# A change to a kernel

A Trainium2 kernel in raw Bass. Each change is traced through the code before it is run; then its result is given, and at the end why.

## The inputs

From the reference program:

~~~python
kernel_name = 'mk_gnn_ffn_d2_gnn_r16_4bb171'
~~~

The reference program's inputs, by name, type and shape:

~~~text
x: float32 [6250, 256]
src: int32 [100000]
dst: int32 [100000]
edge_attr_4: float32 [100000, 4]
edge_weight: float32 [100000]
L0_gnn_W1: float32 [256, 512]
L0_gnn_b1: float32 [512]
L0_gnn_W2: float32 [512, 256]
L0_gnn_b2: float32 [256]
L0_ffn_router_w: float32 [8, 256]
L0_ffn_w1: float32 [8, 256, 256]
L0_ffn_b1: float32 [8, 256]
L0_ffn_w2: float32 [8, 256, 256]
L0_ffn_b2: float32 [8, 256]
L1_gnn_mlp_w: float32 [5, 512, 256]
L1_gnn_mlp_b: float32 [5, 256]
L1_gnn_ew1: float32 [5, 1, 128]
L1_gnn_ew2: float32 [5, 3, 128]
L1_gnn_bn_g: float32 [5, 256]
L1_gnn_bn_b: float32 [5, 256]
L1_ffn_W_gat: float32 [256, 16]
L1_ffn_att_src: float32 [4, 4]
L1_ffn_att_dst: float32 [4, 4]
L1_ffn_b_gat: float32 [16]
L1_ffn_ln_gamma: float32 [16]
L1_ffn_ln_beta: float32 [16]
L1_ffn_W1: float32 [4, 256, 512]
L1_ffn_b1: float32 [4, 512]
L1_ffn_W2: float32 [4, 512, 256]
L1_ffn_b2: float32 [4, 256]
L1_ffn_edge_index: int32 [2, 65536]
~~~

## The kernel

This version passes the check below. Parts that the changes do not touch are left out, as marked.

~~~python
from contextlib import ExitStack
import concourse.bass as bass
from concourse import mybir
F32 = mybir.dt.float32
I32 = mybir.dt.int32
BF16 = mybir.dt.bfloat16
F16 = mybir.dt.float16
ALU = mybir.AluOpType
ACT = mybir.ActivationFunctionType
AX = mybir.AxisListType
ds = bass.ds
P = 128
N, D = 6250, 256
NT = -(-N // P)
NP = NT * P
FB = D // P
# ... lines 17 to 27 left out
U = 4
S = 4
SU = S * U
AHEAD = SU - U
# ... lines 32 to 39 left out
START = 1
TW = D + 4
# ... lines 42 to 45 left out
def chunks_of(edges):
    most = (edges + NT * (P - 1)) // P
    return -(-most // SU) * SU
# ... lines 49 to 56 left out
HW_N = 16
HCODES = HW_N * P
HEAVY = HW_N * E1 // NT // P * P
LIGHT = E1 - HEAVY
LQ = -(-(-(-LIGHT // P) + 1) // SU) * SU
HQ = HEAVY // P + 1
NQ = LQ + HQ
LP = -(-(LQ + NT - 1) // SU) * SU
HP = -(-(HEAVY // P + NT - 1) // SU) * SU
NPR = LP + HP
assert NQ % SU == 0 and LP == LQ + NT - 1
# ... lines 68 to 74 left out
def pairs_before(l):
    return sum(pairs_in(n) for n in range(l))
# ... lines 77 to 81 left out
    def __call__(self, ins, wait=True):
# ... lines 83 to 93 left out
    def sb(self, name, shape, dt=F32):
        return self.ctx.enter_context(self.nc.sbuf_tensor(f"{self.name}_{name}", shape, dt))[:]
# ... lines 96 to 104 left out
class Sort:
    def __init__(self, sp, sh, T, nchunks, key, rec, row, cw, one, cuts=(), keys=NT, win=None):
        parts, self.one, self.keys = P, one, keys
        self.sh, self.parts, self.T, self.nchunks = sh, parts, T, nchunks
# ... lines 109 to 120 left out
        self.after = sp.sb("after", [keys, nchunks])
        self.sums = sp.ps("sums", [P, 512])
        self.earlier, self.all = self.sums[:, 0:keys], self.sums[:, P:P + keys]
# ... lines 124 to 130 left out
    def dve(self, nc, dve):
        sh, parts = self.sh, self.parts
# ... lines 133 to 140 left out
        before, keys = link.n, self.keys
        def counted(w, j):
            dve.wait_ge(self.link, START + before + w - 1)
            nc.vector.tensor_scalar(self.mask[j], self.by, sh.wincol[0:parts, ds(w, 1)], 0.0, ALU.is_equal, ALU.add,
                                    accum_out=self.count[:, ds(w, 1)]).then_inc(self.link, 1)
# ... lines 146 to 168 left out
        sh = self.sh
# ... lines 170 to 178 left out
    def _place(self, nc, dve, link, t0, t1, more):
        sh, parts, n_t, before = self.sh, self.parts, t1 - t0, link.n
# ... lines 181 to 183 left out
        def placed(w, n):
            done = before + w * per
            for j in range(n):
                dve.wait_ge(self.link, START + done - n + 1 + j)
                nc.vector.tensor_scalar(mask[j], win, sh.wincol[0:parts, ds(w + j, 1)], None,
                                        ALU.is_equal).then_inc(self.link, 1)
            for j in range(n):
                dve.wait_ge(self.link, START + done + 1 + j)
                hold(dve)
                nc.vector.tensor_tensor_scan(rank[j], self.one.to_broadcast([parts, n_t]),
                                             mask[j], self.start[0:parts, ds(w + j, 1)], ALU.mult,
# ... lines 195 to 199 left out
            for j in range(n if more else 0):
                dve.wait_ge(self.link, START + done + n + j + 1)
                hold(dve)
                nc.vector.tensor_copy(self.start[0:parts, ds(w + j, 1)],
# ... lines 204 to 220 left out
        sh, parts = self.sh, self.parts
# ... lines 222 to 226 left out
        sh = self.sh
# ... lines 228 to 235 left out
class PackedSort(Sort):
# ... lines 237 to 253 left out
        self.total, self.before = sp.sb("total", [P, 1]), self.sums[:, 3 * P:3 * P + 1]
        self.at, self.over = sp.sb("at", [P, HW_N]), sp.sb("over", [P, HW_N])
        self.totalled, self.ranked = sp.sem("totalled"), sp.sem("ranked")
    def _mark(self, nc, dve, link):
        sh, row = self.sh, slice(PAIR_ROW, PAIR_ROW + 1)
        (away, cand), (rank, other) = self.mask, self.rank
        numbers = sh.wincol[:, 0:NT]
        for h in range(2):
            link(nc.vector.tensor_copy(self.twice[:, h * NT:(h + 1) * NT], sh.src_count))
# ... lines 263 to 269 left out
        link(nc.vector.tensor_reduce(sh.first, self.within, AX.X, ALU.min))
        link(nc.vector.tensor_scalar(sh.first, sh.first, 1000.0, None, ALU.add))
        link(nc.vector.tensor_scalar(self.at, sh.wincol[:, 0:HW_N], sh.first[:, 0:1], None, ALU.add))
# ... lines 273 to 276 left out
        link(nc.vector.tensor_scalar(away, rank, sh.first[:, 0:1], None, ALU.subtract))
# ... lines 278 to 293 left out
    def _tables(self, nc, dve, link):
        sh, keys, row = self.sh, self.keys, slice(PAIR_ROW, PAIR_ROW + 1)
# ... lines 296 to 323 left out
        for lo, hi, first in ((0, LP, 0), (LP, NPR, NT)):
            link(nc.vector.tensor_scalar(self.pair_w[:, lo:hi], self.wide[:, lo:hi], -float(first), float(NT - 1),
# ... lines 326 to 336 left out
        link(nc.vector.tensor_scalar(self.slots, self.work, SU - 1, None, ALU.bitwise_and))
# ... lines 338 to 344 left out
        nc.tensor.matmul(self.before, self.sh.below, self.total, start=True, stop=True).then_inc(self.ranked, 1)
        super().pe(nc, pe)
    def _tables_pe(self, nc, pe):
        sh, keys = self.sh, self.keys
# ... lines 349 to 363 left out
    def __init__(self, sp, T, row, rec, table, last_lanes=P):
# ... lines 365 to 381 left out
def windows_of(nc, engine, cw, chunk, n):
    loads = [nc.values_load_multi_w_load_instructions(
        cw[0:1, ds(chunk + k, 4)], engines=[engine], min_val=0, max_val=NT - 1,
# ... lines 385 to 387 left out
def numbers_of(nc, engine, table, at, n, high):
    return nc.values_load_multi_w_load_instructions(
        table[0:1, ds(at, n)], engines=[engine], min_val=0, max_val=high,
        skip_runtime_bounds_check_because="PackedSort makes it from counts of windows and chunks")[1]
class Gather:
    def __init__(self, sp, nchunks, nodes, table, width, place=True):
        self.nodes, self.table, self.width = nodes, table, width
        self.turns = nchunks // SU
        self.rows = [sp.sb(f"rows{s}", [P, U, width]) for s in range(S)] if place else None
        self.here = [sp.sem(f"here{s}", pool_dma=True) for s in range(S)]
        self.used = sp.sem("used")
    def fetch(self, nc, it, s, first):
        for u in range(U):
            c = first + s * U + u
# ... lines 402 to 404 left out
    def pool_set(self, nc, pool, it, s):
        pool.wait_ge(self.used, START + it * SU + s * U)
        hold(pool)
        self.fetch(nc, it, s, it * SU)
class Aggregate:
    def __init__(self, sp, sh, g, edges, cw, agg, agge=None, place=True, by=None):
        self.by = by
        self.sh, self.g, self.edges, self.cw, self.agg, self.agge = sh, g, edges, cw, agg, agge
# ... lines 413 to 415 left out
        self.bank = [sp.ps(f"bank{u}", [P, 512]) for u in range(U)]
        self.added = [sp.sem(f"added{u}") for u in range(U)]
        if agge is not None:
            self.edge_added = sp.sem("edge_added")
    def dve(self, nc, dve, it0, edge_terms, more_turns=0, more=None):
        turns = self.turns
        def turn(i, last):
            for s in range(S):
                if s + 1 < S:
                    self._matrices(nc, dve, it0 + i, i, s + 1, edge_terms)
                elif not last:
                    self._matrices(nc, dve, it0 + i + 1, i + 1, 0, edge_terms)
                self._sums(nc, dve, it0 + i, i, s, edge_terms)
        self._matrices(nc, dve, it0, 0, 0, edge_terms)
        if more_turns:
            for i in range(0, more_turns):
                turn(i, False)
                more(i)
        for i in range(more_turns, turns - 1):
            turn(i, False)
        turn(turns - 1, True)
    def _matrices(self, nc, dve, it, i, s, edge_terms):
        dve.wait_ge(self.g.used, START + it * SU + s * U)
        hold(dve)
        for u in range(U):
            c = i * SU + s * U + u
            place, weight = self.edges[:, ds(c, 1), 1], self.edges[:, ds(c, 1), 2]
            ins = nc.vector.tensor_scalar(self.hot[s][:, u, :], self.sh.iota, place, weight, ALU.is_equal, ALU.mult)
        ins.then_inc(self.hot_ready, 1)
    def _sums(self, nc, dve, it, i, s, edge_terms):
        for u, w in enumerate(windows_of(nc, mybir.EngineType.DVE, self.cw, i * SU + s * U, U)):
# ... lines 447 to 458 stand in the diff
        for u in range(U):
            pe.wait_ge(self.added[u], START + it * S + s)
            for f in range(FB):
                ins = nc.tensor.matmul(self.bank[u][:, f * P:(f + 1) * P], self.g.rows[s][:, u, f * P:(f + 1) * P],
                                       self.hot[s][:, u, :], start=True, stop=True)
            ins.then_inc(self.g.used, 1)
class FromList(Gather):
    def __init__(self, sp, nchunks, nodes, table, width):
        super().__init__(sp, nchunks, nodes, table, width, place=False)
        self.ready = [sp.sem(f"ready{s}") for s in range(S)]
    def pool_set(self, nc, pool, it, s, first):
        pool.wait_ge(self.ready[s], START + it + 1)
        hold(pool)
        self.fetch(nc, it, s, first)
class PairAggregate(Aggregate):
    HALVES = 2
    def __init__(self, sp, sh, g, sort_tables, agg, agge, place, weight, listed, by, flat):
        rows = sort_tables[PAIR_ROW:PAIR_ROW + 1, :].bitcast(I32)
        super().__init__(sp, sh, g, None, rows[:, 0:NPR], agg, agge, place=False, by=by)
        self.flat, self.listed = flat, listed
        self.slots, self.land = rows[:, PAIR_SLOT:PAIR_SLOT + NPR], rows[:, PAIR_LAND:PAIR_LAND + NPR // U]
        self.free = rows[:, PAIR_FREE:PAIR_FREE + NQ // U]
# ... lines 481 to 501 stand in the diff
        dve.wait_ge(self.g.used, START + pairs_before(l) + i * SU + s * U)
        hold(dve)
        if edge_terms:
            windows = windows_of(nc, mybir.EngineType.DVE, self.cw, i * SU + s * U, U)
        for u in range(U):
            c = i * SU + s * U + u
            place, weight = self.place[:, ds(c, 1)], self.weight[:, ds(c, 1)]
            if edge_terms:
                ins = nc.vector.scalar_tensor_tensor(self.hot[s][:, u, :], self.sh.iota, place,
                                                     self.by[:, ds(windows[u] * P, P)], ALU.is_equal, ALU.mult,
                                                     accum_out=weight)
            else:
# ... lines 514 to 531 stand in the diff
                                       start=True, stop=True)
            ins.then_inc(self.g.used, 1)
    def act(self, nc, act, l, edge_terms, zero, before_set):
        for i in range(0, self.turns_in(l)):
            it = pairs_before(l) // SU + i
# ... lines 537 to 548 stand in the diff
                    for u, slot in enumerate(slots):
                        nc.scalar.activation(attr[:, u, :], self.raw.rearrange("p t w -> p (t w)")[
                            :, ds(slot * RC + 2, 4)], ACT.Identity, bias=zero[:, 0:1],
                                             scale=near[:, u, D:D + 1]).then_inc(self.attr_made, 1)
    def sp(self, nc, sp, l, edge_terms):
        turns, turn0 = chunks_in(l) // SU, chunks_before(l) // SU
        def relay(i, s):
            sp.wait_ge(self.g.here[s], (turn0 + i) * (16 * U) + 16 * U)
            hold(sp)
            if edge_terms:
                sp.wait_ge(self.raw_here[s], i * 16 + 16)
                hold(sp)
            nc.sync.sem_inc(self.landed, 1)
        def give(i, s, done):
            sp.wait_ge(self.copied, done + (START + pairs_before(l)))
            hold(sp)
            if edge_terms:
# ... lines 566 to 568 left out
            if edge_terms:
                sp.dma_start(self.raw[:, s * U:(s + 1) * U, :],
                             self.listed[:, ds(i * SU + s * U, U), :]).then_inc(self.raw_here[s], 16)
# ... lines 572 to 582 left out
class Blocks:
    RING = 3
    def __init__(self, sp, sh, rows, take, table):
        tables = rows[PAIR_ROW:PAIR_ROW + 1, :].bitcast(I32)
        self.sh, self.table = sh, table
        self.windows, self.end = tables[:, LP:NPR], tables[:, PAIR_END:PAIR_END + NT]
        self.source, self.cell = take(P, HP), take(P, HP)
        self.codes = take(P, HCODES // 2).bitcast(F16)
        self.src_hot = [take(P, P // 2).bitcast(BF16) for _ in range(self.RING)]
        self.cell_hot = [take(P, HCODES // 2).bitcast(BF16) for _ in range(self.RING)]
        self.kept = [take(P, HCODES // 2).bitcast(F16) for _ in range(2)]
        self.zero = take(P, 1)
        self.bank = sp.ps("bank", [P, 2 * HCODES])
# ... lines 596 to 598 left out
    def half(self, j):
        return self.bank[:, j * HCODES:(j + 1) * HCODES]
# ... lines 601 to 616 left out
    def pe(self, nc, pe):
        for n in range(0, HP, 4):
            for k, w in enumerate(windows_of(nc, mybir.EngineType.PE, self.windows, n, 4)):
# ... lines 620 to 623 left out
                for b in range(0, HCODES, 512):
                    ins = nc.tensor.matmul(self.bank[:, ds((w & 1) * HCODES + b, 512)], self.src_hot[j],
# ... lines 626 to 628 left out
    def act(self, nc, act):
        act.wait_ge(self.zeroed, START + 1)
        act.wait_ge(self.ready, START + 1)
        for w in range(NT):
# ... lines 633 to 641 left out
            nc.scalar.copy(self.kept[w % 2], self.half(w % 2)).then_inc(self.taken, 1)
# ... lines 643 to 652 left out
class Dense:
    SPAN = 3
# ... lines 655 to 658 left out
    SETS = (LP // SU - FIRST) * S
    def __init__(self, sp, sh, rows, table, blocks, banks):
        tables = rows[PAIR_ROW:PAIR_ROW + 1, :].bitcast(I32)
        self.sh, self.table, self.blocks, self.bank = sh, table, blocks, banks
        self.at = tables[:, PAIR_HEAVY:PAIR_HEAVY + HW_N]
        flat = sh.h.rearrange("p f n -> p (f n)")
        words, slot = HW_N * 3 * D // 2, self.SPAN * HCODES // 2
        self.thirds = flat[:, 0:words].bitcast(BF16).rearrange("p (k q d) -> p k q d", k=HW_N, q=3)
        self.slot = [flat[:, words + j * slot:words + (j + 1) * slot].bitcast(F16).rearrange(
            "p (w c) -> p w c", w=self.SPAN) for j in range(2)]
        at = words + 2 * slot - HW_N * D
        self.fresh = flat[:, at:at + HW_N * D].rearrange("p (k d) -> p k d", k=HW_N)
# ... lines 671 to 682 left out
    def load_table(self, nc, act, l):
        for k0 in range(0, HW_N, 4):
            windows = numbers_of(nc, mybir.EngineType.Activation, self.at, k0, 4, NT - 1)
            for k, w in enumerate(windows):
                act.dma_start(self.fresh[:, k0 + k, :],
                              self.table[ds(w * P, P), 0:D]).then_inc(self.fresh_here, 16)
    def load_blocks(self, nc, act, l, g):
        n = self.width(g)
        act.dma_start(self.slot[g % 2][:, 0:n, :],
# ... lines 692 to 707 left out
    def pe(self, nc, pe, l, i, s):
# ... lines 709 to 711 left out
        for u, q in self.of_set(k):
            g, f = divmod(u, FB)
            n, bank = self.width(g), self.bank[u % len(self.bank)]
            if q == 0:
                pe.wait_ge(self.split, START + l * S)
                pe.wait_ge(self.here[g % 2], (d * len(range(g % 2, self.GROUPS, 2)) + g // 2 + 1) * 16)
                pe.wait_ge(self.joined, START + d * self.UNITS + max(0, u - len(self.bank) + 1))
            per = HW_N // self.QUARTERS
            for w in range(q * per, (q + 1) * per):
                for third in range(3):
                    ins = nc.tensor.matmul(bank[:, 0:n * P].rearrange("p (w c) -> p w c", w=n),
                                           self.thirds[:, w, third, f * P:(f + 1) * P],
                                           self.slot[g % 2][:, 0:n, w * P:(w + 1) * P],
                                           start=(w == 0 and third == 0), stop=(w == HW_N - 1 and third == 2))
            if q == self.QUARTERS - 1:
                ins.then_inc(self.summed, 1)
    def dve(self, nc, dve, l, i, s, settled):
# ... lines 729 to 742 left out
        for u in units:
            g, f = divmod(u, FB)
            n, at = self.width(g) * P, g * self.SPAN * P
            bank = self.bank[u % len(self.bank)][:, 0:n]
            dve.wait_ge(self.summed, START + d * self.UNITS + u + 1)
            nc.vector.tensor_tensor(bank, bank, self.sh.dinv_row[:, at:at + n], ALU.mult).then_inc(self.scaled, 1)
            dve.wait_ge(self.scaled, START + d * self.UNITS + u + 1)
            to = self.sh.agg[:, f, at:at + n]
            nc.vector.tensor_tensor(to, to, bank, ALU.add).then_inc(self.joined, 1)
            dve.wait_ge(self.joined, START + d * self.UNITS + u + 1)
def group_rows(table, g):
    return table[ds(g * GW, GW), :].rearrange("(t p) d -> p t d", p=P)
class Ffn:
    def __init__(self, sp, sh, tok, E, HB, w1, b1, w2, b2, func, share, base, out):
        self.sh, self.tok, self.E, self.HB, self.func, self.share = sh, tok, E, HB, func, share
# ... lines 758 to 782 left out
    def sp(self, nc, sp):
# ... lines 784 to 795 left out
        whole, rest = rows // P, rows % P
        at = (NG - 1) * GW
        sp.dma_start(self.out[at:at + whole * P, :].rearrange("(t p) d -> p t d", p=P),
                     self.acc[:, 0:whole, :]).then_inc(self.stored, 16)
        if rest:
            sp.dma_start(self.out[at + whole * P:at + rows, :], self.acc[0:rest, whole, :]).then_inc(self.stored, 16)
        sp.wait_ge(self.stored, START + NG * 16 + (16 if rest else 0))
    def pe(self, nc, pe):
        E, HB = self.E, self.HB
        def up(g, e):
            pe.wait_ge(self.loaded[e], self.OTHER if e else self.FIRST)
            for b in range(HB):
                j = b % 2
                pe.wait_ge(self.act_done[j], START + (g * E + e) * (HB // 2) + b // 2)
                for m in range(2):
                    for f in range(FB):
                        ins = nc.tensor.matmul(self.pre[j][:, m, 0:HW], self.w1[:, e, f, b * P:(b + 1) * P],
                                               self.tok[:, f, ds(g * GW + m * HW, HW)], start=(f == 0),
# ... lines 814 to 845 left out
    def dve(self, nc, dve):
# ... lines 847 to 849 left out
        for g in range(0, NG):
            dve.wait_ge(self.base_here, (g + 1) * 16)
            for e in range(E):
                for s in range(GT):
                    j = s % 4
                    n = len(range(j, GT, 4))
                    share = self.share[:, ds(g * GT + s, 1), e]
# ... lines 857 to 864 left out
class LastFfn:
    def __init__(self, sp, sh, tok, HB, w1, b1, w2, b2, share, base, out, parts, take):
        self.tok, self.HB, self.d, self.share, self.base, self.out = tok, HB, (w1, b1, w2, b2), share, base, out
        self.parts = parts
        tiles = [take(P, GT, D) for _ in range(7)] + [sp.sb("tile", [P, GT, D])]
# ... lines 870 to 885 left out
    def sp(self, nc, sp):
        rows = self.out.shape[0] - (NG - 1) * GW
        whole, rest = rows // P, rows % P
# ... lines 889 to 902 left out
        j, at = (NG - 1) % 2, (NG - 1) * GW
        sp.wait_ge(self.y_used, START + NG * GT)
        sp.dma_start(self.out[at:at + whole * P, :].rearrange("(t p) d -> p t d", p=P),
                     self.acc[j][:, 0:whole, :]).then_inc(self.stored[j], 16)
        if rest:
            sp.dma_start(self.out[at + whole * P:at + rows, :],
                         self.acc[j][0:rest, whole, :]).then_inc(self.stored[j], 16)
# ... lines 910 to 973 left out
class Norm:
    def __init__(self, sp, sh, src, normed=None, both=None, tok=None, head=None, head_out=None, add=None,
                 summed=None, depth=2):
        self.sh, self.src, self.normed, self.both, self.tok = sh, src, normed, both, tok
        self.head, self.head_out, self.add, self.summed = head, head_out, add, summed
# ... lines 979 to 989 left out
        if tok is not None:
            self.slot = sp.sb("slot", [P, GT, D])
            self.copied = [sp.sem(f"copied{j}") for j in range(2)]
            self.slotted = sp.sem("slotted")
        if head is not None:
            self.M = head_out.shape[2]
            self.prod = sp.ps("prod", [P, 512])
            self.head_done, self.head_used = sp.sem("head_done"), sp.sem("head_used")
        if add is not None:
            self.raw = sp.sb("raw", [P, FB, GW])
            self.applied = sp.sem("applied")
            self.added = [sp.sem(f"added{j}") for j in range(2)]
# ... lines 1002 to 1007 left out
    def sp(self, nc, sp):
# ... lines 1009 to 1017 left out
        def store(g, j):
            if self.summed is not None:
                sp.wait_ge(self.added[0], START + (g + 1) * 4)
                hold(sp)
                sp.wait_ge(self.added[1], START + (g + 1) * 3)
# ... lines 1023 to 1040 left out
    def dve(self, nc, dve):
        def group(g, j, i, last):
# ... lines 1043 to 1045 left out
            if self.add is not None:
                for t in range(GT):
                    dve.wait_ge(self.add_turned, START + g * GT + t + 1)
                    nc.vector.tensor_tensor(x[:, t, :], x[:, t, :], self.turn[t % 2][:, 0:D],
                                            ALU.add).then_inc(self.added[t % 2], 1)
                dve.wait_ge(self.added[0], START + (g + 1) * 4)
                dve.wait_ge(self.added[1], START + (g + 1) * 3)
# ... lines 1053 to 1075 left out
            if self.head is not None:
                dve.wait_ge(self.head_done, START + (g + 1) * GT)
                nc.vector.tensor_copy(self.head_out[:, ds(g * GT, GT), :],
                                      self.prod[:, 0:GT * 64].rearrange("p (t m) -> p t m", t=GT)[:, :, 0:self.M]
                                      ).then_inc(self.head_used, 1)
        self.groups(dve, group)
    def pe(self, nc, pe):
        if self.add is None and self.tok is None:
            return
        for g in range(0, NG):
            if self.add is not None:
                pe.wait_ge(self.applied, START + g + 1)
                for t in range(GT):
                    j = t % 2
                    pe.wait_ge(self.added[j], START + g * (4 - j) + t // 2)
# ... lines 1091 to 1094 left out
            def head(t):
# ... lines 1096 to 1098 left out
                for f in range(FB):
                    ins = nc.tensor.matmul(self.prod[:, t * 64:t * 64 + self.M], self.slot[:, t, f * P:(f + 1) * P],
                                           self.head[:, f, :], start=(f == 0), stop=(f == FB - 1))
                ins.then_inc(self.head_done, 1)
            for t in range(GT):
                j = t % 2
                pe.wait_ge(self.xn_done, START + g * GT + t + 1)
                pe.wait_ge(self.copied[j], START + g * (4 - j) + t // 2)
# ... lines 1107 to 1114 left out
    def act(self, nc, act):
        for g in range(0, NG):
            if self.add is not None:
                act.wait_ge(self.add_turned, START + g * GT)
                for f in range(FB):
                    ins = nc.scalar.activation(self.raw[:, f, :], self.add[:, f, ds(g * GW, GW)], ACT.Identity,
# ... lines 1121 to 1124 left out
            for t in range(GT if self.tok is not None else 0):
                j = t % 2
                act.wait_ge(self.turned, START + g * GT + t + 1)
                if self.head is not None:
                    act.wait_ge(self.head_done, START + g * GT)
                    nc.scalar.copy(self.slot[:, t, :], self.turn[2 + j][:, 0:D]).then_inc(self.slotted, 1)
                nc.scalar.copy(self.tok[:, :, ds((g * GT + t) * P, P)],
                               self.turn[2 + j][:, 0:D].rearrange("p (f n) -> p f n", f=FB)).then_inc(self.copied[j], 1)
class Degree:
    COLS = 16
    def __init__(self, sp, sh, win, place, out, wincol, iota):
        self.sh, self.win, self.place, self.out = sh, win, place, out
        self.wincol, self.iota = wincol, iota
# ... lines 1138 to 1142 left out
        bank = sp.ps("bank", [P, 512])
# ... lines 1144 to 1163 left out
        sh = self.sh
# ... lines 1165 to 1190 left out
class Layers:
# ... lines 1192 to 1197 left out
        self.sh, self.scat, self.d, self.table = sh, scat, (mlp_w, mlp_b, ew1, ew2, bn_g, bn_b), table
# ... lines 1199 to 1262 left out
    def act(self, nc, act):
        sh = self.sh
# ... lines 1265 to 1280 left out
        for l in range(LAYERS):
# ... lines 1282 to 1293 left out
            for b in range(U):
                act.wait_ge(self.a.added[b], START + pairs_before(l + 1) // U)
# ... lines 1296 to 1307 left out
        at = PART_D + NORM_D + BUILD_D
        self.scat.pool(nc, pool, at, at + FIRST_D)
        at = at + FIRST_D
# ... lines 1311 to 1320 left out
    def pe(self, nc, pe):
        sh = self.sh
        nc.tensor.sem_inc(self.g.used, AHEAD)
# ... lines 1324 to 1361 left out
        for l in range(LAYERS):
# ... lines 1363 to 1373 left out
            if l == 0:
# ... lines 1375 to 1377 left out
                for b in range(U):
                    pe.wait_ge(self.a.added[b], START + NPR // U)
                for m in range(self.TILES):
                    edge(m)
    def dve(self, nc, dve):
        sh = self.sh
# ... lines 1384 to 1418 left out
        def after_set(l, i, s):
            def settled():
                dve.wait_ge(self.a.added[U - 1], START + pairs_before(l) // U + i * S + s + 1)
# ... lines 1422 to 1433 left out
        for l in range(LAYERS):
# ... lines 1435 to 1440 left out
            for b in range(U):
                dve.wait_ge(self.a.added[b], START + pairs_before(l + 1) // U)
# ... lines 1443 to 1494 left out
class Tail:
# ... lines 1496 to 1506 left out
    def __init__(self, sp, sh, h16, table, edges, cw, share, d, weights, ys, room):
        self.sh, self.h16, self.table, self.edges, self.cw, self.d = sh, h16, table, edges, cw, d
# ... lines 1509 to 1511 left out
        flat = sh.agg.rearrange("p f n -> p (f n)")
# ... lines 1513 to 1519 left out
        self.prod = sp.sb("prod", [P, NT, HX])
# ... lines 1521 to 1525 left out
        self.R = U * TRI
        self.spreads = [sp.sb(f"spreads{j}", [self.R, HEADS, P], BF16) for j in range(2)]
        self.sel = sp.sb("sel", [self.R, U, P], BF16)
        self.sel_f = self.prod.rearrange("p t h -> p (t h)")[0:self.R, 0:U * P].rearrange("p (u n) -> p u n", u=U)
# ... lines 1530 to 1537 left out
        self.b2r = flat[0:3, NC2 * AW:NC2 * AW + self.ALL * D].rearrange("p (e d) -> p e d", e=self.ALL)
# ... lines 1539 to 1545 left out
        self.bank = [sp.ps(f"bank{h}", [P, 512]) for h in range(2)]
# ... lines 1547 to 1549 left out
        halves = lambda bank: [bank[:, 0:D], bank[:, D:2 * D]]
        self.pt, self.pn, self.pd = self.tr.bitcast(BF16), halves(self.bank[0]), [self.bank[1], sp.ps("paid", [P, 512])]
# ... lines 1552 to 1612 left out
    def act(self, nc, act):
        sh = self.sh
# ... lines 1615 to 1622 left out
        def lift(g, j):
# ... lines 1624 to 1626 left out
            nc.scalar.copy(self.thirds[j % 2], self.rows[s][:, :, AW:GAW].bitcast(BF16)).then_inc(self.lifted, 1)
            nc.scalar.copy(self.all[:, ds(k * U, U), :], self.rows[s][:, :, 0:AW]).then_inc(self.kept, 1)
        def experts(g, pieces):
            for e, n in pieces:
# ... lines 1631 to 1638 left out
                else:
# ... lines 1640 to 1643 left out
                    nc.scalar.copy(self.keep[:, t, :], self.y[t % 2][:, 0:D]).then_inc(self.y_kept, 1)
# ... lines 1645 to 1660 left out
        def keep_turned(k, h):
            act.wait_ge(self.turn_done, START + k + 1)
            nc.scalar.copy(self.turned[h].rearrange("p u n -> p (u n)"), self.pt).then_inc(self.turn_kept, 1)
# ... lines 1664 to 1679 left out
    def pe(self, nc, pe):
        sh = self.sh
# ... lines 1682 to 1688 left out
        def chunk(g, j, u):
# ... lines 1690 to 1694 left out
            bank = self.bank[u % 2]
            nc.tensor.matmul(bank, self.cold[j % 2][:, u, :], self.off.rearrange("p a n -> p (a n)"), start=True,
                             stop=False)
            nc.tensor.matmul(bank, self.sel[:, u, :], self.spreads[j % 2].rearrange("p a n -> p (a n)"), start=False,
                             stop=True).then_inc(self.spread, 1)
        def up(g, e, n):
# ... lines 1701 to 1705 left out
            for f in range(FB):
                ins = nc.tensor.matmul(self.pre[n % 2][:, 0:HW], self.w1[e][:, f, b * P:(b + 1) * P],
                                       sh.h[:, f, ds(g * GW + m * HW, HW)], start=(f == 0), stop=(f == FB - 1))
# ... lines 1709 to 1749 left out
        def look_up(k, h):
# ... lines 1751 to 1753 left out
            for u, w in enumerate(windows):
                ins = nc.tensor.matmul(self.pn[h][:, u * 6 * HEADS:(u + 1) * 6 * HEADS], self.turned[h][:, u, :],
                                       self.node3[:, ds(w, 1), :, :].rearrange("p o q c -> p (o q c)"),
# ... lines 1757 to 1785 left out
    def _max(self, nc, dve, c, w, red):
        dve.wait_ge(self.reduced, START + c + 2)
        dve.wait_ge(self.maxed, START + c)
        to = self.top[:, ds(w, 1), :]
        nc.vector.tensor_tensor(to, to, red, ALU.max).then_inc(self.maxed, 1)
    def dve(self, nc, dve):
        sh = self.sh
# ... lines 1793 to 1800 left out
        for n, to in ((0, self.row[:, :, 0:HEADS]), (1, self.node[:, :, 0:HEADS])):
            link(nc.vector.tensor_tensor(self.prod, self.h16, across(n), ALU.mult))
            link(nc.vector.tensor_reduce(to, by_head(self.prod), AX.X, ALU.add))
# ... lines 1804 to 1826 left out
        def matrices(g, j):
# ... lines 1828 to 1831 left out
            for u in range(U):
                ins = nc.vector.tensor_scalar(self.cold[j % 2][:, u, :], sh.iota, self.edges[:, ds(k * U + u, 1), 1],
                                              None, ALU.not_equal)
            ins.then_inc(self.cold_ready, 1)
        def largest(g, j, last):
# ... lines 1837 to 1841 left out
            for u, w in enumerate(windows):
                dve.wait_ge(self.spread, START + k * U + u + 1)
                nc.vector.tensor_reduce(red[:, u, :], self.bank[u % 2].rearrange("p (a n) -> p a n", a=HEADS), AX.X,
# ... lines 1845 to 1858 left out
        node_rest = self.prod[:, :, 0:2 * HEADS]
# ... lines 1860 to 1874 left out
        def edge_matrices(k, h):
# ... lines 1876 to 1878 left out
            for u in range(V):
                ins = nc.vector.tensor_scalar(self.hot[h][:, u, :], sh.iota, self.edges[:, ds(k * V + u, 1), 1], None,
# ... lines 1881 to 1893 left out
        def add(k, h, last=False):
# ... lines 1895 to 1897 left out
            for u, w in enumerate(windows):
                dve.wait_ge(self.summed, START + k * V + u)
                to = self.sums[:, ds(w, 1), :].rearrange("p o c -> p (o c)")
# ... lines 1901 to 1903 left out
        def step(k, h, last, first=False):
            rows = self.all[:, ds(k * V, V), :]
# ... lines 1906 to 1925 left out
            if first:
# ... lines 1927 to 1944 left out
        link(nc.vector.tensor_tensor(by_head(self.prod), by_head(out), wide, ALU.mult))
        link(nc.vector.tensor_tensor(self.prod, self.prod, across(2), ALU.add))
        mean = self.top[:, :, 0]
        over = self.top[:, :, 0:1].to_broadcast([P, NT, HX])
        link(nc.vector.tensor_reduce(mean, self.prod, AX.X, ALU.add))
        link(nc.vector.tensor_scalar(mean, mean, 1.0 / HX, None, ALU.mult))
        link(nc.vector.tensor_tensor(self.prod, self.prod, over, ALU.subtract))
        link(nc.vector.tensor_tensor(out, self.prod, self.prod, ALU.mult))
# ... lines 1953 to 1956 left out
        link(nc.vector.tensor_tensor(self.prod, self.prod, over, ALU.mult))
        link(nc.vector.tensor_tensor(self.prod, self.prod, across(3), ALU.mult))
        link(nc.vector.tensor_tensor(self.prod, self.prod, across(4), ALU.add))
        link(nc.vector.tensor_reduce(self.gate.v, self.prod.rearrange("p t (h x) -> p t x h", h=HEADS), AX.X, ALU.add))
        link(nc.vector.tensor_scalar(self.gate.v, self.gate.v, 1.0 / HEADS, None, ALU.mult))
        self.gate.dve(nc, dve, link)
class AddTurned:
    def __init__(self, sp, sh, table):
        self.sh, self.table = sh, table
# ... lines 1966 to 1968 left out
        self.turned, self.added = sp.sem("turned"), sp.sem("added")
    def sp(self, nc, sp):
        def load(t, j, n):
            sp.wait_ge(self.turned, START + t - 1) if n is None else sp.wait_ge(self.turned, START)
            hold(sp)
            sp.dma_start(self.x[j], self.table[ds(t * P, P), :]).then_inc(self.here[j], 16)
# ... lines 1975 to 1980 left out
    def pe(self, nc, pe, i, j):
        t = i * 2 + j
        pe.wait_ge(self.here[j], i * 16 + 16)
        pe.wait_ge(self.added, START + t)
# ... lines 1985 to 1989 left out
    def dve(self, nc, dve, t):
        dve.wait_ge(self.turned, START + t + 1)
        hold(dve)
        to = self.sh.agg[:, :, ds(t * P, P)]
        nc.vector.tensor_tensor(to, to, self.turn.rearrange("p (f n) -> p f n", f=FB), ALU.add).then_inc(self.added, 1)
class Spread:
    FROM = LQ // P
    def __init__(self, sp, sh, take, numbers, srcs, pair_q, pair_w, place, source, cell):
        self.sh, self.numbers, self.pair_q, self.pair_w, self.place = sh, numbers, pair_q, pair_w, place
        self.srcs, self.blocks = srcs[:, self.FROM * P:NQ], (source, cell)
        n = NQ - self.FROM * P
        self.lane = take(P, 1)
        self.turned = [take(P, P) for j in range(2)]
        self.picks = [take(P, NPR) for j in range(2)]
        self.code, self.code_i, self.code_j = take(P, n), take(P, n).bitcast(I32), take(P, n).bitcast(I32)
        self.window, self.below = take(P, n), take(P, n)
        self.code_turned = [take(P, P) for j in range(2)]
        self.got, self.fits = take(P, HP), take(P, HP)
        self.got_i = take(P, HP).bitcast(I32)
# ... lines 2009 to 2040 left out
    def _codes(self, nc, link):
        sh, code, i, j = self.sh, self.code, self.code_i, self.code_j
# ... lines 2043 to 2046 left out
        link(nc.vector.tensor_scalar(self.window, self.window, sh.first[:, 0:1], None, ALU.subtract))
# ... lines 2048 to 2079 left out
def program(nc, x, src, dst, edge_attr_4, edge_weight, L0_gnn_W1, L0_gnn_b1, L0_gnn_W2, L0_gnn_b2, L0_ffn_router_w,
            L0_ffn_w1, L0_ffn_b1, L0_ffn_w2, L0_ffn_b2, L1_gnn_mlp_w, L1_gnn_mlp_b, L1_gnn_ew1, L1_gnn_ew2,
            L1_gnn_bn_g, L1_gnn_bn_b, L1_ffn_W_gat, L1_ffn_att_src, L1_ffn_att_dst, L1_ffn_b_gat, L1_ffn_ln_gamma,
            L1_ffn_ln_beta, L1_ffn_W1, L1_ffn_b1, L1_ffn_W2, L1_ffn_b2, L1_ffn_edge_index, out, last_phase=99):
    table = lambda name, shape: nc.dram_tensor(name, shape, F32, kind="Internal").ap()
    x0, xn0, x1, both1, x2, x3 = (table(n, [NP, D]) for n in ("x0", "xn0", "x1", "both1", "x2", "x3"))
    listA, listC, listD = (table(n, [P * c, r]) for n, c, r in
                           (("listA", NC1, RA), ("listC", NQ, RC), ("listD", NC2, RD)))
    dinv = table("dinv", [NT, P])
    nodesC, nodesD = table("nodesC", [NP, TW]), table("nodesD", [NP, GAW])
    blocks = nc.dram_tensor("blocks", [NT, P, HCODES], F16, kind="Internal").ap()
    parts_y = [table(f"part_y{e}", [NP, D]) for e in range(Tail.ALL)]
    lanes = lambda lst: lst.rearrange("(p c) w -> p (c w)", p=P)
    with ExitStack() as whole:
        sb = lambda name, shape, dt=F32: whole.enter_context(nc.sbuf_tensor(name, shape, dt))[:]
        sh = Shared()
        rows = sb("rows", [P, NP])
        cwD = rows[64:65, 0:NC2].bitcast(I32)
# ... lines 2098 to 2105 stand in the diff
            def take(parts, *shape):
                n = 1
                for d in shape:
                    n *= d
                piece = flat[0:parts, at[0]:at[0] + n]
                at[0] += n
                return piece if len(shape) == 1 else piece.rearrange("p (t w) -> p t w", w=shape[1])
            return take
        take = cut(sh.h)
        cwA = take(1, NC1).bitcast(I32)
# ... lines 2116 to 2121 stand in the diff
        scatD = Scatter(Space(nc, whole, [], "scatD"), E2T, rowD, recD, listD)
        take = cut(sh.agg)
        src_sb, dst_sb = take(P, E1T).bitcast(I32), take(P, E1T).bitcast(I32)
        sh.chunkrow, sh.below = take(P, max(NC1, NPR)), take(P, P)
        wt_sb, attr_sb = take(P, E1T), take(P, E1T, 4)
        from_sb, to_sb = take(P, E2T).bitcast(I32), take(P, E2T).bitcast(I32)
        def phase(name, build):
            sems = []
            with ExitStack() as mem:
                build(lambda part: Space(nc, mem, sems, f"{name}_{part}"))
            numbers = sorted(s.num for s in sems)
            while numbers:
                n = next((i for i in range(1, len(numbers)) if numbers[i] != numbers[0] + i), len(numbers))
                nc.sync.sem_clear(range(numbers[0], numbers[n - 1] + 1))
                numbers = numbers[n:]
# ... lines 2137 to 2139 left out
        def setup(space):
# ... lines 2141 to 2143 left out
            sort.counts = sh.src_count
# ... lines 2145 to 2150 left out
            def load(sp, to, of, done):
                whole, rest = of[0:E1W * P], of[E1W * P:E1]
                if len(of.shape) == 1:
                    sp.dma_start(to[:, 0:E1W], whole.rearrange("(p t) -> p t", p=P)).then_inc(done, 16)
                    sp.dma_start(to[0:E1R, E1W:E1T], rest.rearrange("(p t) -> p t", t=1)).then_inc(done, 16)
                else:
                    sp.dma_start(to[:, 0:E1W, :], whole.rearrange("(p t) w -> p t w", p=P)).then_inc(done, 16)
                    sp.dma_start(to[0:E1R, E1W, :], rest).then_inc(done, 16)
            with nc.Block() as block:
# ... lines 2160 to 2182 left out
                def _(pool):
# ... lines 2184 to 2189 left out
                    nc.gpsimd.iota(sh.wincol, [[1, 2 * NT]], base=0, channel_multiplier=0,
# ... lines 2191 to 2220 left out
                def _(act):
                    act.wait_ge(loaded, 8 * 16)
                    act.wait_ge(ready, START + 1)
                    nc.scalar.copy(recA.bitcast(I32)[:, :, 0], dst_sb)
                    nc.scalar.copy(recA[:, :, 2], wt_sb).then_inc(recs, 1)
                    nc.scalar.copy(recC.bitcast(I32)[:, :, 0], src_sb)
                    nc.scalar.copy(recC[:, :, 2:6], attr_sb)
                    nc.scalar.copy(recD.bitcast(I32)[:, :, 0], from_sb).then_inc(recs, 1)
# ... lines 2229 to 2239 left out
        def place_first(space):
            norm = Norm(space("norm"), sh, x0, normed=xn0, depth=1)
            with ExitStack() as psum:
                numbers = space("numbers")
                bank, numbers_made = numbers.ps("bank", [P, 512]), numbers.sem("made")
                one = bank[:, 0:1]
# ... lines 2246 to 2269 left out
        def first_sums(space):
# ... lines 2271 to 2276 left out
            bank, numbers_made = numbers.ps("bank", [P, 512]), numbers.sem("made")
            iota, wincol = bank[:, 0:P], bank[:, P:P + NT]
            deg = Degree(space("deg"), sh, winC, recC[:, :, 1], dinv, wincol, iota)
            here, zeroed = sp_.sem("here", dma=True), sp_.sem("zeroed")
            with nc.Block() as block:
# ... lines 2282 to 2297 left out
                def _(dve):
                    nc.vector.memset(sh.agg, 0.0).then_inc(zeroed, 1)
                    nc.vector.tensor_copy(iota, sh.iota).then_inc(numbers_made, 1)
                    nc.vector.tensor_copy(wincol, sh.wincol[:, 0:NT]).then_inc(numbers_made, 1)
# ... lines 2302 to 2305 left out
                    def between(t):
                        if t < NT:
                            dve.wait_ge(a.added[U - 1], START + (t + 1) * S)
                            add.dve(nc, dve, t)
                            dve.wait_ge(add.added, START + t + 1)
# ... lines 2311 to 2316 left out
                def _(pe):
                    nc.tensor.sem_inc(g.used, AHEAD)
# ... lines 2319 to 2407 left out
        def messages(space):
# ... lines 2409 to 2413 left out
            with ExitStack() as part:
                space2 = lambda n: Space(nc, part, sp_.sems, "msg_" + n)
                norm = Norm(space2("norm"), sh, x2, tok=sh.h)
                take = cut(sh.agg)
                source, cell = take(P, HP), take(P, HP)
                listed = take(P, NQ, RC)
                spread = Spread(space2("spread"), sh, take, listed[:, :, 1], listed.bitcast(I32)[:, :, 0],
                                rows[:, PAIR_Q:PAIR_Q + NPR], rows[:, PAIR_W:PAIR_W + NPR], place, source, cell)
                with nc.Block() as block:
# ... lines 2423 to 2429 left out
                    def _(act):
# ... lines 2431 to 2433 left out
                        nc.scalar.copy(edges, listed.bitcast(I32)[:, :, 0])
# ... lines 2435 to 2586 left out
~~~

## The check

Each version is built for the chip and then run in the instruction-level simulator with its race detector on. The run must end, and the outputs must be finite and agree with the reference within bounds. A version can fail by a data race, a semaphore race, a deadlock, NaN or inf, wrong values, a read of memory that it has not written, or a refusal by the build. The simulator fills memory that was never written with NaN and refuses most reads of bytes that still belong to an earlier tile.

## Change 1, to the kernel above

~~~diff
--- before.py
+++ after.py
@@ -447,12 +447,14 @@
             dve.wait_ge(self.g.used, START + it * SU + (s * U + u + 1 + AHEAD))
             dve.wait_ge(self.added[(u - 1) % U], START + it * S + s + (u > 0))
             to = self.agg[:, :, ds(w * P, P)]
-            prod = self.bank[u][:, 0:D].rearrange("p (f n) -> p f n", f=FB)
+            prod = self.product(u, s, edge_terms).rearrange("p (f n) -> p f n", f=FB)
             nc.vector.tensor_tensor(to, to, prod, ALU.add).then_inc(self.added[u], 1)
             if edge_terms:
                 dve.wait_ge(self.edge_added, START + it * SU + (s * U + u + U))
                 te = self.agge[:, ds(w * P, P)]
                 nc.vector.tensor_tensor(te, te, self.bank[u][0:4, D:D + P], ALU.add).then_inc(self.edge_added, 1)
+    def product(self, u, s, edge_terms):
+        return self.bank[u][:, 0:D]
     def pe_set(self, nc, pe, it, s):
         pe.wait_ge(self.hot_ready, START + it * S + (s + 1))
         pe.wait_ge(self.g.here[s], it * (16 * U) + 16 * U)
@@ -481,21 +483,28 @@
         self.place, self.weight = place, weight
         self.near = [sp.sb(f"near{h}", [P, U, TW]) for h in range(self.HALVES)]
         self.attr = [sp.sb(f"attr{h}", [P, U, 4]) for h in range(self.HALVES)]
+        self.third = sp.sb("third", [P, U, D])
         self.raw = sp.sb("raw", [P, SU, RC])
         self.raw_here = [sp.sem(f"raw_here{s}", dma=True) for s in range(S)]
         self.landed, self.copied, self.attr_made = sp.sem("landed"), sp.sem("copied"), sp.sem("attr_made")
     @staticmethod
     def turns_in(l):
         return pairs_in(l) // SU
+    def copies(self, l, i, s):
+        if l == 0:
+            return self.near[s % self.HALVES], self.attr[s % self.HALVES]
+        n = (pairs_before(l) // SU + i) * S + s
+        return (*self.near, self.third)[n % 3], None
     def dve(self, nc, dve, l, edge_terms, after_set):
         turns = self.turns_in(l)
-        self._matrices(nc, dve, l, 0, 0, edge_terms)
+        for s in range(2):
+            self._matrices(nc, dve, l, 0, s, edge_terms)
         for i in range(turns):
             for s in range(S):
-                if s + 1 < S:
-                    self._matrices(nc, dve, l, i, s + 1, edge_terms)
+                if s + 2 < S:
+                    self._matrices(nc, dve, l, i, s + 2, edge_terms)
                 elif i + 1 < turns:
-                    self._matrices(nc, dve, l, i + 1, 0, edge_terms)
+                    self._matrices(nc, dve, l, i + 1, s + 2 - S, edge_terms)
                 self._sums(nc, dve, pairs_before(l) // SU + i, i, s, edge_terms)
                 after_set(i, s)
     def _matrices(self, nc, dve, l, i, s, edge_terms):
@@ -514,18 +523,22 @@
                 ins = nc.vector.tensor_scalar(self.hot[s][:, u, :], self.sh.iota, place, weight, ALU.is_equal,
                                               ALU.mult)
         ins.then_inc(self.hot_ready, 1)
+    def product(self, u, s, edge_terms):
+        at = 0 if edge_terms else s % 2 * D
+        return self.bank[u][:, at:at + D]
     def pe_set(self, nc, pe, l, i, s, edge_terms):
-        near, attr = self.near[s % self.HALVES], self.attr[s % self.HALVES]
         it = pairs_before(l) // SU + i
+        near, attr = self.copies(l, i, s)
         pe.wait_ge(self.hot_ready, START + it * S + (s + 1))
         for u in range(U):
             pe.wait_ge(self.copied, START + it * SU + (s * U + u + 1))
-            pe.wait_ge(self.added[u], START + it * S + s)
+            pe.wait_ge(self.added[u], START + it * S + s - (0 if edge_terms else 1))
             if edge_terms:
                 pe.wait_ge(self.attr_made, START + it * SU + (s * U + u + 1))
                 pe.wait_ge(self.edge_added, START + it * SU + (s * U + u + 1))
+            product = self.product(u, s, edge_terms)
             for f in range(FB):
-                ins = nc.tensor.matmul(self.bank[u][:, f * P:(f + 1) * P], near[:, u, f * P:(f + 1) * P],
+                ins = nc.tensor.matmul(product[:, f * P:(f + 1) * P], near[:, u, f * P:(f + 1) * P],
                                        self.hot[s][:, u, :], start=True, stop=True)
             if edge_terms:
                 ins = nc.tensor.matmul(self.bank[u][0:4, D:D + P], attr[:, u, :], self.hot[s][:, u, :],
@@ -537,12 +550,13 @@
             land = numbers_of(nc, mybir.EngineType.Activation, self.land, i * S, S, NQ // U)
             for s in range(S):
                 before_set(i, s)
-                near, attr = self.near[s % self.HALVES], self.attr[s % self.HALVES]
+                near, attr = self.copies(l, i, s)
                 slots = numbers_of(nc, mybir.EngineType.Activation, self.slots, i * SU + s * U, U, SU - 1)
-                act.wait_ge(self.g.used, START + it * SU + (s * U + AHEAD - (self.HALVES - 1) * U))
+                act.wait_ge(self.g.used, START + it * SU + (s * U + AHEAD - (1 if edge_terms else 2) * U))
                 act.wait_ge(self.landed, (land[s] & 255) + (START + chunks_before(l) // U))
                 for u, slot in enumerate(slots):
-                    nc.scalar.copy(near[:, u, :], self.flat[:, ds(slot * TW, TW)]).then_inc(self.copied, 1)
+                    w = TW if edge_terms else D
+                    nc.scalar.copy(near[:, u, 0:w], self.flat[:, ds(slot * TW, w)]).then_inc(self.copied, 1)
                 if edge_terms:
                     act.wait_ge(self.copied, START + it * SU + (s * U + U))
                     hold(act)
@@ -2098,8 +2112,7 @@
         sh.agge = rows[0:4, :]
         sh.h, sh.agg = sb("h", [P, FB, NP]), sb("agg", [P, FB, NP])
         sh.ident, sh.iota, sh.ones = (sb(n, [P, P]) for n in ("ident", "iota", "ones"))
-        sh.wincol = sb("wincol", [P, 2 * NT])
-        sh.src_count, sh.first = sb("src_count", [P, NT]), sb("first", [P, 1])
+        sh.first = sb("first", [P, 1])
         sh.scale, sh.shift, sh.dinv_col = sb("scale", [P, FB]), sb("shift", [P, FB]), sb("dinv_col", [P, NT])
         def cut(whole_tile):
             flat, at = whole_tile.rearrange("p f n -> p (f n)"), [0]
@@ -2116,6 +2129,7 @@
         recA, recC = take(P, E1T, RA), take(P, E1T, RC)
         rowA, rowC = take(P, E1T).bitcast(I32), take(P, E1T).bitcast(I32)
         winC = take(P, E1T)
+        sh.wincol, sh.src_count = take(P, 2 * NT), take(P, NT)
         recD, rowD = sb("recD", [P, E2T, RD]), sb("rowD", [P, E2T], I32)
         scatA = Scatter(Space(nc, whole, [], "scatA"), E1T, rowA, recA, listA, E1R or P)
         scatC = Scatter(Space(nc, whole, [], "scatC"), E1T, rowC, recC, listC, E1R or P)
~~~

### Trace

1. Hunks in order.
- `Aggregate._sums` reads `self.product(u, s, edge_terms)`. The base class returns `bank[u][:, 0:D]`.
- `PairAggregate` gains `third` [P, 4, 256] fp32, 4096 bytes per partition. `copies` picks the buffer: `near[s % 2]` in layer 0, one of three by `n % 3` later.
- `dve` builds `hot` two sets ahead instead of one.
- `product` picks half `s % 2` of `bank[u]` when there are no edge terms. `pe_set` then waits for `added[u]` one lower.
- `act` waits for `g.used` one set lower in later layers and copies D columns instead of TW.
- `sh.wincol` (98 columns) and `sh.src_count` (49 columns) move from their own tensors into the tail of `sh.h`.

2. Base class. `product` returns the slice used before, so `first_sums` is unchanged. `rearrange("p (f n) -> p f n", f=FB)` receives 256 columns in both classes. This closes.

3. Does the deeper `hot` pipeline overwrite a live matrix? Let n be the set number over all layers. `nc.tensor.sem_inc(self.g.used, AHEAD)` adds 12, and each chunk adds 1. The wait `START + pairs_before(l) + i * SU + s * U` is START + 4n, so 4n - 12 chunks are finished and sets 0..n-4 are done. `hot[s]` was last used by set n-4. For n = 4 the threshold is START + 16, meaning set 0 is complete. The buffer is free.

4. Does DVE block itself? Trip 0 issues matrices 0, 1, 2, then sums 0. Trip 2 issues matrices 4, which needs PE set 0, already needed by sums 0. In general matrices n+2 need set n-2, whose sums DVE has already issued. At s = 2 and 3 the next turn gets indices 0 and 1. The last turn adds none. Every set is built once, and `hot_ready` reaches START + n + 1 as PE expects. No cycle.

5. Near buffers in later layers. `START + it * SU + (s * U + AHEAD - 2 * U)` equals START + 12 + 4(n - 2), so sets 0..n-3 are complete. The buffer `n % 3` was last used by n-3. For a middle n = 400, set 397 is done and index 1 is free. The last set obeys the same formula. PE calls the same `copies`, and waits for `copied` at START + 4n + u + 1 before reading.

6. Layer change. Layer 0 alternates two buffers, while the next layer starts at n0 = NPR / 4 with index `n0 % 3`, which may be the buffer of n0-1 or n0-2. The local wait covers only n0-3. However, `Layers.act` has `act.wait_ge(self.a.added[b], START + pairs_before(l + 1) // U)` for each b. Those additions follow PE's reads, so the buffers are free. Later layers keep one modulo rule.

7. Copy width. Matmuls read `near[:, u, f * P:(f + 1) * P]`, columns 0..255. Column D is read as `scale=near[:, u, D:D + 1]` only under `edge_terms`, where `w = TW`. `third` has D columns and receives D. The second result `None` is used only in edge-term branches, tied to layer 0 provided the call passes edge terms there. Nothing unwritten is read.

8. Bytes of the product halves. In a later layer set n writes columns 0..255 if n is even, 256..511 if odd, because S = 4 keeps the parity of s and n equal. PE waits for `added[u] >= START + n - 1`, so sums 0..n-2 of that u are complete. The previous writer of the same half is n-2. The bytes are safe. At the end of layer 0, PE waits for all `added[b]` at START + NPR // U, so half 0 is free too. Each product matmul has `start=True, stop=True`, so clearing the bank's flags harms no open accumulation.

9. Is a bank also kept apart? `self.bank = [sp.ps(f"bank{u}", [P, 512]) ...]` holds 512 fp32, exactly one 2 KiB bank. Both halves therefore lie in the same bank, in all four quadrants. Take an odd set n in a later layer and u = 0:
- DVE in sums n-1 waits for `g.used` showing chunk (n-1, 0) complete, then reads `bank[0][:, 0:256]`.
- PE in set n waits for `hot_ready` START + n + 1, `copied`, and `added[0] >= START + n - 1`, then writes `bank[0][:, 256:512]`.
The value `added[0] = START + n - 1` is reached after sums n-2. The increment of sums n-1, which would prove that DVE's read finished, gives START + n and is no longer required.

10. Does another wait restore the order? Matrices n are issued before sums n-2 in the new loop, so `hot_ready` for n can be met before sums n-1 begin. `copied` for n depends on ACT, whose own PE wait is for set n-3. Set n-1's completion on PE enables DVE's read but does not finish it. PE can thus finish set n-1 and start set n, chunk 0, while DVE is reading the other half. In the old form `added[u] >= START + n` closed exactly this pair. No replacement is printed. Dense work between sets can move the timing, but its waits concern its own banks and units and are not required for every set.

11. What the overlap means. The Trainium skill's page on PSUM states that a TensorE write and a VectorE read of one bank and quadrant may not coincide, disjoint columns included; it raises PSUM_COLLISION and the reads can be wrong. Separate halves do not satisfy that rule. In layer 0 the full `added[u]` wait remains, and the edge read is covered by `edge_added`, so the exposure begins in later layers.

12. Moved tables. `take(P, 2 * NT)` and `take(P, NT)` return 2-D slices on 128 partitions after `winC`. Setup's `nc.gpsimd.iota(sh.wincol, ...)` writes the first. `first_sums` copies `sh.wincol[:, 0:NT]` while `winC` and `recC`, also in `sh.h`, are still live there. `messages` later overwrites `sh.h` through `tok=sh.h`; its printed `Spread` code uses the separately kept `sh.first`. Any other late readers would be in omitted lines, where the writer of `src_count` is. No printed read follows the overwrite. The move gives back 588 bytes against 4096 added, and neither the remaining SBUF nor the tail capacity of `sh.h` can be totalled from the printed constants.

13. Weighing. The pipeline depth, buffer rotation and byte ownership hold. The expected first fault is the unordered PE write and DVE read of opposite halves of one `bank[u]` in the layers without edge terms. It repeats at every neighbouring pair of sets there, though whether two accesses coincide depends on timing and on bank-level checking. Space and late use of `wincol` are weaker risks. The forecast is a PSUM bank conflict.

Verdict before the run: it fails with a data race (chance of passing: 38 in 100).

### Result

The version failed with a data race.

~~~text
PsumBankConflict: PSUM bank conflict (core 0): PE WRITE(p6_layers_bank0) and the earlier DVE READ(p6_layers_bank0) both use PSUM bank 0, partitions 0-31, and nothing orders them: the earlier instruction is DVE instruction #7854 and engine PE is only synchronized with DVE instructions through #7849.
Prior Instruction I-161803 : DVE TensorTensor out=[dt.float32@agg_set:R[DVE_tmp_161808][[12544, 128], [6272, 2], [1, 128]]] in=[dt.float32@agg_set:R[DVE_tmp_161808][[12544, 128], [6272, 2], [1, 128]], dt.float32@p6_layers_bank0_set:[[512, 128], [1, 256]]] op=AluOpType.add  update:S[p6_layers_added0]++1
Current Instruction I-121597 :  PE Matmult wait:S[p6_layers_added0]>=221 out=[dt.float32@p6_layers_bank0_set+256:[[512, 128], [1, 128]]] in=[dt.float32@p6_layers_hots_set+512:[[2048, 128], [1, 128]], dt.float32@p6_layers_third_set:[[1024, 128], [1, 128]]] start_tensor_calc=True stop_tensor_calc=True tile_size=(128, 128) tile_position=(0, 0) 
~~~

## Trying a fix

Step 9 found it. Wait `added0 >= 221` is n = 221; `bank0_set+256` is its odd half. PE is ordered through DVE #7849, not read #7854. Halves that run concurrently need separate banks: pair chunks within a set, alternate bank pairs between sets, and order each whole pair's writes and reads.

~~~diff
--- before.py
+++ after.py
@@ -445,5 +445,5 @@
     def _sums(self, nc, dve, it, i, s, edge_terms):
         for u, w in enumerate(windows_of(nc, mybir.EngineType.DVE, self.cw, i * SU + s * U, U)):
-            dve.wait_ge(self.g.used, START + it * SU + (s * U + u + 1 + AHEAD))
+            dve.wait_ge(self.g.used, START + it * SU + (s * U + self.last_in_bank(u, edge_terms) + 1 + AHEAD))
             dve.wait_ge(self.added[(u - 1) % U], START + it * S + s + (u > 0))
             to = self.agg[:, :, ds(w * P, P)]
@@ -454,4 +454,6 @@
                 te = self.agge[:, ds(w * P, P)]
                 nc.vector.tensor_tensor(te, te, self.bank[u][0:4, D:D + P], ALU.add).then_inc(self.edge_added, 1)
+    def last_in_bank(self, u, edge_terms):
+        return u
     def product(self, u, s, edge_terms):
         return self.bank[u][:, 0:D]
@@ -524,7 +526,11 @@
                                               ALU.mult)
         ins.then_inc(self.hot_ready, 1)
+    def last_in_bank(self, u, edge_terms):
+        return u if edge_terms else u | 1
     def product(self, u, s, edge_terms):
-        at = 0 if edge_terms else s % 2 * D
-        return self.bank[u][:, at:at + D]
+        if edge_terms:
+            return self.bank[u][:, 0:D]
+        at = u % 2 * D
+        return self.bank[s % 2 * (U // 2) + u // 2][:, at:at + D]
     def pe_set(self, nc, pe, l, i, s, edge_terms):
         it = pairs_before(l) // SU + i
@@ -533,5 +539,5 @@
         for u in range(U):
             pe.wait_ge(self.copied, START + it * SU + (s * U + u + 1))
-            pe.wait_ge(self.added[u], START + it * S + s - (0 if edge_terms else 1))
+            pe.wait_ge(self.added[self.last_in_bank(u, edge_terms)], START + it * S + s - (0 if edge_terms else 1))
             if edge_terms:
                 pe.wait_ge(self.attr_made, START + it * SU + (s * U + u + 1))
~~~

Even sets use banks 0 and 1, odd sets banks 2 and 3. DVE reads a pair only after both chunks are written; PE reuses it only after both reads of set n - 2. No wait needs a later DVE action, and memory totals stay equal. The risk is left-out code that shares these banks or reads the moved `wincol` late, and any fault hidden behind this one. A pass is more likely than not. Chance of passing: 75 in 100.

The patched version passed the check.

The run confirms that separate banks for neighbouring sets, with waits that cover both chunks of a pair, remove the conflict and leave no second fault in the check; the patched version was not run on a chip. The patch cures the fault and keeps the two-set depth. It gives up two overlaps in the layers without edge terms: DVE's sum of an even chunk now waits for PE's write of the odd chunk too, and PE's write of an even chunk waits for the odd chunk's sum of set n-2. No run tested either wait alone.

## Why change 1 failed

The rule is on the Trainium skill's PSUM page: a TensorE write and a VectorE read of one bank and quadrant must not coincide, even on disjoint columns, so they have to be ordered. Before the change, PE's wait for `added[u]` at START + n required the sum of set n-1 from that bank. On a chip, overlap in time would raise error 1004 and could give wrong reads.

The trace in hindsight. Steps 9 and 10 decided it, and both hold. Step 12 left the space and later readers of `wincol` open. The patched version keeps the moved tables and `third` and passes, so in the check those doubts close. It likewise keeps the deeper `hot` pipeline, the three-buffer rotation and the D-wide copy, which supports steps 3 to 7. Step 13 left open whether accesses must coincide to be caught; the message answers that missing order alone is enough for the check.

To carry over. When a PSUM product is double-buffered to relax a wait by one set, check that the two buffers lie in different banks, or in different quadrants of one bank, which products on all 128 partitions cannot do. Where chunks share a bank and a quadrant, the waits must order each engine's accesses there against the other engine's accesses to every chunk in it.
